# A change to a kernel

A Trainium2 kernel in raw Bass. Each change is traced through the code before it is run; then its result is given, and at the end why.

## The inputs

From the reference program:

~~~python
kernel_name = 'mk_gnn_resnorm_d2_gnn_r8_43d098'
~~~

The reference program's inputs, by name, type and shape:

~~~text
x: float32 [6250, 128]
src: int32 [100000]
dst: int32 [100000]
edge_attr_64: float32 [100000, 64]
edge_weight: float32 [100000]
L0_gnn_Wm: float32 [257, 128]
L0_gnn_bm: float32 [128]
L0_gnn_W1: float32 [256, 128]
L0_gnn_b1: float32 [128]
L0_gnn_W2: float32 [128, 128]
L0_gnn_b2: float32 [128]
L1_gnn_node_att_W: float32 [3, 128, 128]
L1_gnn_rel_att_W: float32 [3, 128, 128]
L1_gnn_rel_att_W1: float32 [3, 64, 128]
L1_gnn_rel_att_b1: float32 [3, 128]
L1_gnn_rel_att_W2: float32 [3, 128]
L1_gnn_rel_att_b2: float32 [3]
L1_gnn_node_fc_W: float32 [128, 128]
L1_gnn_node_fc_b: float32 [128]
L1_gnn_edge_fc_W: float32 [64, 64]
L1_gnn_edge_fc_b: float32 [64]
L1_gnn_out_fc_W: float32 [256, 128]
L1_gnn_out_fc_b: float32 [128]
L1_gnn_gate_W: float32 [128, 1]
L1_gnn_gate_b: float32 [1]
~~~

## The kernel

This version passes the check below. Parts that the changes do not touch are left out, as marked.

~~~python
from contextlib import ExitStack
import concourse.bass as bass
from concourse import mybir
F32 = mybir.dt.float32
I32 = mybir.dt.int32
BF16 = mybir.dt.bfloat16
F32R = mybir.dt.float32r
ALU = mybir.AluOpType
ACT = mybir.ActivationFunctionType
X = mybir.AxisListType.X
P = 128
N, E, D, DE, M = 6250, 100000, 128, 64, 3
# ... lines 13 to 17 left out
GJ = 4
NG = 8
# ... lines 20 to 28 left out
ROOT = float(2.0 ** 50)
PAD_DST = 8191
SRC, DST, ST, FIRST, START = 0, P, 2 * P, 3 * P, 3 * P + 1
TW = 3 * P + 8
EP = 784
EC = EP * P
PG = EP // GJ
G4 = GJ * P
EPS = 1e-5
MINIT = -(-(NT - TAIL * GJ) // IJ)
MAXIT = -(-(NT + -(-N // W) - TAIL * GJ) // IJ)
assert MAXIT * IJ + TAIL * GJ <= JP and NBLK == CB * NCH and NT < PAD_DST
GATE_BANKS = (7, 0, 1, 2, 3, 4)
class Count:
    def __init__(self, eng, sem, base=0):
        self.eng, self.sem, self.base, self.n = eng, sem, base, 0
    def add(self, ins):
        self.n += 1
        ins.then_inc(self.sem, 1)
        return self.n
    def wait(self, n=None):
        self.eng.wait_ge(self.sem, self.base + (self.n if n is None else n))
    def link(self, ins):
        self.add(ins)
        self.wait()
class Semaphores:
    def __init__(self, nc):
        self.nc, self.open, self.ended = nc, [], []
    def __call__(self, *names):
        got = [self.nc.alloc_semaphore(n) for n in names]
        self.open += got
        return got
    def kept(self, *names):
        return [self.nc.alloc_semaphore(n) for n in names]
    def clear_ended(self):
        for s in self.ended:
            self.nc.gpsimd.sem_clear(s)
    def phase_over(self):
        for s in self.ended:
            self.nc.release_semaphore(s)
        self.open, self.ended = [], self.open
def tensors(nc, ctx):
    def sb(name, shape, dt=F32):
        return ctx.enter_context(nc.sbuf_tensor(name, shape, dt))
    t = {}
    t["shift_ident"] = sb("shift_ident", [P, 1 + P])
    t["ident"], t["shift"] = t["shift_ident"][:, 1:1 + P], t["shift_ident"][:, 0:P]
    t["one"] = sb("one", [P, 1])
    t["iota_w"] = sb("iota_w", [P, W])
    t["nit"] = sb("nit", [P, 2], I32)
    t["src_col"] = sb("src_col", [P, JP], I32)
    t["rel_col"] = sb("rel_col", [P, JP])
    t["iota_r"] = sb("iota_r", [P, P])
    t["iota_c"] = sb("iota_c", [P, NBLK])
    t["end_idx"] = sb("end_idx", [P, NBLK], I32)
    t["tile_of_job"] = sb("tile_of_job", [P, JC], I32)
    t["hT"] = sb("hT", [P, ACCW])
    t["has_n"] = sb("has_n", [P, NBLK])
    t["gate_n"] = sb("gate_n", [P, NBLK])
    t["acc"] = sb("acc", [P, 5, ACCW])
    t["gate_col"] = sb("gate_col", [P, M, JP])
    late = Carve(t["src_col"][:, :].bitcast(F32))
    t["wout"], t["outb"], t["gb"] = late((1 + M) * P), late(P), late(1)
    t["banks"] = ctx.enter_context(nc.psum_tensor("banks", [P, 8, 512], F32))
    t["psum"] = [t["banks"][:, i, :] for i in range(8)]
# ... lines 94 to 99 stand in the diff
    def __call__(self, cols, dt=F32, parts=P):
        words = cols if dt in (F32, I32) else -(-cols // 2)
        ap = self.region[0:parts, self.at:self.at + words]
        self.at += words
        assert self.at <= self.region.shape[1], self.at
        return ap if dt == F32 else ap.bitcast(dt)
class RunsInput:
    def __init__(self, nc, ctx, new_sems, t):
        (self.edges_loaded, self.weights_loaded, self.x_loaded, self.out_weights_loaded, self.tables_stored) = new_sems.kept(
            "b_edges_loaded", "b_weights_loaded", "b_x_loaded", "b_out_weights_loaded", "b_tables_stored")
        self.gathered = new_sems.kept(*[f"b_gathered{s}" for s in range(RG)])
        self.ca = ca = region(nc, ctx, "b_region", 8190)
        self.cb = cb = Carve(t["acc"][:, 2:5, :].rearrange("p a b -> p (a b)"))
        self.H = cb(HB * ST16 * P).rearrange("p (k f) -> p k f", f=P)
        self.rows = cb(RG * G4).rearrange("p (s j f) -> p s j f", s=RG, j=GJ)
        self.idx, self.wgt, self.rst = ca(EP, I32), ca(EP), ca(EP)
        self.sideI = ca(4, I32)
        self.weT, self.w1, self.be = ca(2 * DE, parts=DE), ca(M * P, parts=DE), ca(1, parts=DE)
        self.b1, self.w2 = ca(M), ca(M)
        self.wwb = ca(P)
        self.wd, self.w1a, self.w1b, self.w2n = ca(P), ca(P), ca(P), ca(P)
        self.bm, self.hb1 = ca(1), ca(1)
        self.b2r = ca(P)
        ow = Carve(t["gate_col"][:, :, :].rearrange("p a b -> p (a b)"))
        self.att, self.rel = ow(M * P), ow(M * P)
        self.o1, self.o2, self.wout = ow(P), ow(P), ow((1 + M) * P)
    def load_edges(self, sp, i):
        by_part = lambda ap, off: ap[off:off + EC].rearrange("(p k) -> p k", p=P)
        for to, src in ((self.idx, by_part(i["src"], 0)), (self.rst.bitcast(I32), by_part(i["dst"], 1)),
                        (self.sideI[:, 0:2], by_part(i["dst"], 0)[:, 0:2]),
                        (self.sideI[:, 2:4], by_part(i["dst"], 1 + EP)[:, 0:2]), (self.wgt, by_part(i["w"], 0))):
            sp.dma_start(to, src).then_inc(self.edges_loaded, 16)
    def load_feature_weights(self, sp, i):
        for to, src in ((self.wwb, i["ww"].partition_broadcast(P)), (self.weT[:, 0:DE], i["weT"]),
                        (self.weT[:, DE:2 * DE], i["weT"]),
                        (self.w1.rearrange("d (m f) -> d m f", m=M), i["w1"].rearrange("m d f -> d m f")),
                        (self.be, i["be"]), (self.hb1, i["b1"]), (self.b1, i["b1T"]), (self.w2, i["w2T"])):
            sp.dma_start(to, src).then_inc(self.weights_loaded, 16)
    def load_out_weights(self, sp, i):
        for to, src in ((self.att.rearrange("p (m f) -> p m f", m=M), i["attT"].rearrange("m j d -> j m d")),
                        (self.rel.rearrange("p (m f) -> p m f", m=M), i["relT"].rearrange("m j d -> j m d")),
                        (self.o1, i["outW"][0:D, :]), (self.o2, i["outW"][D:2 * D, :])):
            sp.dma_start(to, src).then_inc(self.out_weights_loaded, 16)
    def load_node_weights(self, sp, i):
        for to, src in ((self.wd, i["Wm"][0:D, :]), (self.w1a, i["W1"][0:D, :]), (self.w1b, i["W1"][D:2 * D, :]),
                        (self.w2n, i["W2"]), (self.bm, i["bm"]), (self.b2r, i["b2v"].partition_broadcast(P))):
            sp.dma_start(to, src).then_inc(self.x_loaded, 16)
    def gather(self, pool, d, g, j):
        s, k = g % RG, g * GJ + j
        pool.indirect_dma_start(self.rows[:, s, j, :], None, d["B"],
                                bass.IndirectOffsetOnAxis(self.idx[:, k:k + 1], 0)).then_inc(self.gathered[s], 16)
def phase_tables(nc, new_sems, t, i, d, runs):
    with ExitStack() as ctx:
        (ld, ldw, cst, ch, stt, peS, peR, peT, cpT, pb, bcp) = new_sems("a_loaded", "a_ws_loaded", "a_consts", "a_chain", "a_tiles_stored",
            "a_prefix_done", "a_rows_done", "a_transposed", "a_transposed_copied", "a_b_product", "a_b_copied")
        jr, = new_sems.kept("a_jobs_gathered")
        flat = runs.tables_stored
        ldx = new_sems(*[f"a_x_loaded{c}" for c in range(NCH)])
        bst = new_sems("a_b_even_stored", "a_b_odd_stored")
        accf = t["acc"][:, :, :].rearrange("p a b -> p (a b)")
        ca = cb = Carve(accf)
        v3 = lambda ap, a: ap.rearrange("p (a b) -> p a b", a=a)
        dI = v3(ca(TC * P, I32), TC)
        prevI = v3(ca(TC * P, I32), TC)
        srcI = v3(ca(TC * P, I32), TC)
# ... lines 165 to 182 left out
        bank = t["psum"]
        ident, ones = t["ident"], ca(P)
        block = ctx.enter_context(nc.Block())
        @block.gpsimd
        def _(pool):
# ... lines 188 to 192 left out
            c.add(nc.gpsimd.affine_select(out=ident[:, :], in_=ident[:, :], compare_op=ALU.not_equal, fill=1.0,
                                          base=0, pattern=[[-1, P]], channel_multiplier=1))
            c.add(nc.gpsimd.affine_select(out=upper, in_=ones, compare_op=ALU.is_gt, fill=0.0,
# ... lines 196 to 306 left out
        def _(pe):
# ... lines 308 to 323 left out
            for k in range(TC):
                last = nc.tensor.matmul(bank[2 + k // 4][:, k % 4 * P:k % 4 * P + P],
                                        rec[:, k, START:START + 1].to_broadcast([P, P]), ident[:, :],
# ... lines 327 to 331 left out
            nc.tensor.matmul(bank[0][0:JC, 0:P], base, ident[:, :], start=True, stop=True).then_inc(peT, 1)
            pe.wait_ge(ch, CH_BASE)
            for n, field in enumerate((job[:, :, SRC:SRC + P], rel)):
                for half in range(2):
                    if n:
                        pe.wait_ge(cpT, 2 * n - 1 + half)
                    for k in range(4):
                        last = nc.tensor.matmul(bank[2 + half][:, k * P:(k + 1) * P], field[:, half * 4 + k, :],
                                                ident[:, :], start=True, stop=True)
# ... lines 341 to 346 left out
                    act.wait_ge(bst[c % 2], 16 * (c // 2))
                k = 4 + c % 2 * 2
                nc.scalar.activation(bo[c % 2][:, 0:4 * P], bank[k][:, :], ACT.Copy)
                nc.scalar.activation(bo[c % 2][:, 4 * P:CN], bank[k + 1][:, 0:CN - 4 * P], ACT.Copy).then_inc(bcp, 1)
CH_KM = 12
CH_REC = CH_KM + 3 + 1
CH_TJ = CH_REC + 3 + 2 + JC + 1
CH_BASE = CH_TJ + 8 + 1
def group_bases(nc, ring, eng_type, q, count=GJ):
    at = q % NG * GJ
    _, v = nc.values_load_multi_w_load_instructions(
        ring[0:1, at:at + count], engines=[eng_type], min_val=0, max_val=N,
        skip_runtime_bounds_check_because="the table's entries are held to at most N when it is made")
    return v
def iterations(eng, t):
    return eng.value_load(t["nit"][0:1, 0:1], min_val=MINIT, max_val=MAXIT)
def iterations_but_one(eng, t):
    return eng.value_load(t["nit"][0:1, 1:2], min_val=MINIT - 1, max_val=MAXIT - 1)
def gather_rows(nc, pool, t, table, idx, rows, idx_ready, rows_used, rows_turned, weights_turned, gathered, after_first,
                products_done, scored, spread):
    rest = iterations_but_one(pool, t)
    def gathers(q, part=range(GJ)):
        hold(pool)
        for j in part:
            s = q * GJ + j
            pool.indirect_dma_start(rows[:, s, :], None, table,
                                    bass.IndirectOffsetOnAxis(idx[:, s:s + 1], 0)).then_inc(gathered[q], 16)
    pool.wait_ge(idx_ready, NG)
    for q in range(NG):
        if q in PRODUCTS_BY:
            pool.wait_ge(products_done, PRODUCTS_BY[q])
        if q in TURNED_BY:
            pool.wait_ge(rows_turned, TURNED_BY[q] + NG)
        gathers(q)
        if q == 0:
            after_first()
    with pool.Fori(0, rest) as it:
        for q in range(NG):
            pool.wait_ge(rows_turned, it * NG + (NG + q - LAG + 1 + NG))
            pool.wait_ge(idx_ready, it * NG + (NG + q + 1))
            pool.wait_ge(rows_used, it * NG + (NG + q + 1))
            gathers(q, range(0, GJ // 2))
            pool.wait_ge(weights_turned, it * NG + (NG + q - LAGW + 1 + NG))
            gathers(q, range(GJ // 2, GJ))
    for q in range(TAIL):
        pool.wait_ge(idx_ready, rest * NG + (NG + q + 1))
        pool.wait_ge(rows_used, rest * NG + (NG + q + 1))
        gathers(q)
RG = 6
LAG = 3
PRODUCTS_BY = {2: 4, 3: 8, 4: 13}
TURNED_BY = {5: 1, 6: 2, 7: 3}
LAGW = 6
ST16 = 16
LASTST = 4
AHEAD = 3
HB = 3
LEASH = 4
LOOKS_FROM = 12
NE = 8
NEC = -(-PG // NE)
UNITS = PG // 2
UC = NE // 2
assert PG == 2 * UNITS and NE == 2 * UC
MARK_AT, SEL_AT, COUNT_AT, STEP = 2, 0, 7, 2
# ... lines 412 to 417 stand in the diff
def phase_runs(nc, new_sems, t, i, d, runs):
    with ExitStack() as ctx:
        (pre, pre2, ch, ex, flg, hse, tm, ra, dt, gc, ohd, sel, cnt, has, fxi, fxd, enT, enc, enb,
         hr, hrc, gd, h1, h1c, h2, h2d, xbd, owp, owc, ows) = new_sems(*["b_" + n for n in (
                "fold_product", "fold_copied", "chain", "extra_chain", "flag_rows",
                "setup_done", "mlp_product", "relu_done", "dots_done", "gates_copied", "owner_marked",
                "owner_rows", "owner_counted", "counts_shifted", "fix_index", "fix_done",
                "end_turned", "end_scanned", "end_turned_back", "has_rows", "has_copied", "part_done", "hidden",
                "hidden_copied", "hidden_out", "hidden_out_taken", "x_biased", "out_product", "out_copied",
                "out_stored")])
        fg, fsc = new_sems.kept("b_fix_gathered", "b_fix_stored")
        ld, wld, xl, owl, gat = (runs.edges_loaded, runs.weights_loaded, runs.x_loaded, runs.out_weights_loaded, runs.gathered)
        hst = new_sems(*[f"b_runs_stored{s}" for s in range(HB)])
        eld = new_sems("b_even_features_loaded", "b_odd_features_loaded")
        gst = new_sems(*[f"b_gates_stored{s}" for s in range(2)])
        ca, cb, rows, H = runs.ca, runs.cb, runs.rows, runs.H
        other = Carve(t["gate_col"][:, :, :].rearrange("p a b -> p (a b)"))
        rt = [[c(2 * G4) for _ in range(M)] for c in (cb, other)]
        wgt, rst, dF = runs.wgt, runs.rst, ca(EP + 1)
        dI = rst.bitcast(I32)
        ea = cb(2 * UC * G4).rearrange("p (s e) -> p s e", s=2 * UC)
        gout = [cb(G4) for _ in range(2)]
        wf, w2m = ca(M * P), ca(M * (W + 1))
        weT, w1, be, b1, w2, wwb, sideI = runs.weT, runs.w1, runs.be, runs.b1, runs.w2, runs.wwb, runs.sideI
        bf = ca(M)
        side = ca(4)
        mine = ca(NBLK), ca(NBLK)
        later = ca(P)
        oh = [ca(P) for _ in range(2)]
        scr = ca(EP)
        cp = ca(2 * NBLK).rearrange("p (a b) -> p a b", a=2)
        cross, pen, single, fix = ca(1), ca(1), ca(1), ca(1)
        fixI = ca(1, I32)
        penrow, crossrow = ca(P), ca(P)
        total, prev = ca(NBLK), ca(NBLK)
        ctot, inn, fixrows, fixed = ca(P), ca(P), ca(P), ca(P)
        wd, w1a, w1b, w2n, bm, hb1, b2r = runs.wd, runs.w1a, runs.w1b, runs.w2n, runs.bm, runs.hb1, runs.b2r
        nhb1 = ca(1)
        hrep, G = cb(G4), cb(G4)
        att, rel, o1, o2, wout = runs.att, runs.rel, runs.o1, runs.o2, runs.wout
        xT = t["hT"]
        negH1 = t["acc"][:, 0, :]
        xb = t["acc"][:, 1, 0:NP].rearrange("p (b f) -> p b f", f=P)
        bank, banks = t["psum"], t["banks"]
        ident = t["ident"]
        two = lambda k, a, z: banks[:, k:k + 2, a:z]
        halves = lambda ap: ap.rearrange("p (h e) -> p h e", h=2)
        block = ctx.enter_context(nc.Block())
        LASTR = 2 * EP
        def all_stored(s):
            n = len(range(s, EP // ST16, HB))
            return 16 * (n + LASTST - 1 if (EP // ST16 - 1) % HB == s else n)
        def r_done(k):
            return 2 * k + 3 if k < EP - 1 else LASTR
        @block.gpsimd
        def _(pool):
            for g in range(AHEAD, PG):
                if g >= RG:
                    pool.wait_ge(ch, r_done(4 * (g - RG) + 3))
                u = g // 2
                for j in range(GJ):
                    if u > LEASH and (g % 2, j) == (0, 0):
                        pool.wait_ge(dt, u - 3 if u >= LOOKS_FROM else u - LEASH)
                    if u >= LOOKS_FROM and (g % 2, j) == (0, 2):
                        pool.wait_ge(tm, M * u - 5)
                    if u >= LOOKS_FROM and (g % 2, j) == (1, 1):
                        pool.wait_ge(tm, M * u - 3)
                    if u >= LOOKS_FROM and (g % 2, j) == (1, 3):
                        pool.wait_ge(dt, u - 2)
                    runs.gather(pool, d, g, j)
            new_sems.clear_ended()
            pool.wait_ge(fxi, 1)
            for s in range(HB):
                pool.wait_ge(hst[s], all_stored(s))
            pool.indirect_dma_start(fixrows, None, d["runs"],
                                    bass.IndirectOffsetOnAxis(fixI[:, 0:1], 0)).then_inc(fg, 16)
            pool.wait_ge(fxd, 1)
            pool.indirect_dma_start(d["runs"], bass.IndirectOffsetOnAxis(fixI[:, 0:1], 0), fixed, None
                                    ).then_inc(fsc, 16)
            pool.wait_ge(fsc, 16)
        @block.sync
        def _(sp):
            sp.wait_ge(owc, 1)
            sp.dma_start(d["wout"], wout).then_inc(ows, 16)
            for b in range(EP // ST16):
                s = b % HB
                steps = ST16 if b < EP // ST16 - 1 else ST16 // LASTST
                for a in range(0, ST16, steps):
                    sp.wait_ge(ch, r_done(ST16 * b + a + steps - 1))
                    sp.dma_start(d["runs"][0:EC, :].rearrange("(p k) f -> p k f", p=P)
                                 [:, ST16 * b + a:ST16 * b + a + steps, :],
                                 H[:, s * ST16 + a:s * ST16 + a + steps, :]).then_inc(hst[s], 16)
                if b == 1:
                    sp.wait_ge(runs.tables_stored, (1 + 1 + 1 + GJ + 1) * 16)
                    sp.dma_start(xb.rearrange("p b f -> p (b f)"), i["xrow"]).then_inc(xl, 16)
            for s in range(HB):
                sp.wait_ge(hst[s], all_stored(s))
            sp.wait_ge(xl, 7 * 16)
        @block.tensor
        def _(pe):
            pe.wait_ge(wld, 8 * 16)
            nc.tensor.matmul(bank[0][:, 0:M * P], weT, w1, start=True, stop=True)
            for m in range(M):
                last = nc.tensor.matmul(bank[1][:, m:m + 1], w1[:, m * P:(m + 1) * P], be, start=True, stop=True)
            last.then_inc(pre, 1)
            pe.wait_ge(flg, 1)
            nc.tensor.matmul(bank[2][:, 0:P], cross.to_broadcast([P, P]), ident[:, :], start=True, stop=True)
            nc.tensor.matmul(bank[2][:, P:2 * P], pen.to_broadcast([P, P]), ident[:, :], start=True, stop=True
                             ).then_inc(pre, 1)
            pe.wait_ge(owl, 4 * 16)
            for k in range(M):
                nc.tensor.matmul(bank[3][:, 0:P], att[:, k * P:(k + 1) * P], o1, start=(k == 0), stop=(k == M - 1))
            for m in range(M):
                last = nc.tensor.matmul(bank[3][:, (1 + m) * P:(2 + m) * P], rel[:, m * P:(m + 1) * P], o2,
                                        start=True, stop=True)
# ... lines 533 to 542 stand in the diff
                        last = nc.tensor.matmul(bank[4 + n % 2 * 2 + h][:, :],
                                                wf[h * DE:(h + 1) * DE, m * P:(m + 1) * P],
# ... lines 545 to 550 stand in the diff
                for h in range(2):
                    for m in range(M):
                        col = m * (W + 1) + 1 - h
                        last = nc.tensor.matmul(bank[3][m * W:(m + 1) * W, :], w2m[:, col:col + W],
                                                rt[u % 2][m][:, h * G4:(h + 1) * G4], start=(h == 0), stop=(h == 1))
                last.then_inc(dt, 1)
            def owner_rows(b):
                pe.wait_ge(ohd, b + 1)
                if b:
                    pe.wait_ge(cnt, b)
                nc.tensor.matmul(bank[1][:, 0:EP // 2], oh[b % 2], dF[:, 0:EP // 2], start=True, stop=True)
                nc.tensor.matmul(bank[2][:, 0:EP // 2 + 1], oh[b % 2], dF[:, EP // 2:EP + 1], start=True, stop=True
                                 ).then_inc(sel, 1)
            def hidden_out(c):
                z, n = widths(c)
                pe.wait_ge(h1c, c + 1)
                for k in range(z):
                    last = nc.tensor.matmul(bank[0][:, k * P:(k + 1) * P], negH1[:, c * G4 + k * P:c * G4 + (k + 1) * P],
                                            w2n, start=True, stop=True)
                last.then_inc(h2, 1)
            def shifted_counts():
                pe.wait_ge(cnt, NBLK)
                view = bank[0][:, 0:2 * NBLK].rearrange("p (a b) -> p a b", a=2)
                nc.tensor.matmul(view, t["shift"], cp, start=True, stop=True)
                nc.tensor.matmul(bank[0][0:1, 2 * NBLK:4 * NBLK], ident[:, P - 1:P], cp, start=True, stop=True
                                 ).then_inc(has, 1)
            def node_part(c):
                z, n = widths(c)
                if c == 0:
                    pe.wait_ge(xl, 7 * 16)
                    pe.wait_ge(has, 2)
                else:
                    pe.wait_ge(h2d, c)
                    pe.wait_ge(gd, c)
                for k in range(z):
                    nc.tensor.matmul(bank[0][:, k * P:(k + 1) * P],
                                     t["has_n"][:, 4 * c + k:4 * c + k + 1].to_broadcast([P, P]), ident[:, :],
                                     start=True, stop=True)
                nc.tensor.matmul(bank[1][:, 0:n], wd, xT[:, c * G4:c * G4 + n], start=True, stop=True).then_inc(hr, 1)
            def hidden_part(c):
                z, n = widths(c)
                pe.wait_ge(gd, c + 1)
                if c:
                    pe.wait_ge(h1c, c)
                nc.tensor.matmul(bank[2][:, 0:n], w1a, xT[:, c * G4:c * G4 + n], start=True, stop=False)
# ... lines 596 to 601 stand in the diff
                    dots(g // 2)
                b, off = divmod(g - SEL_AT, STEP)
                if 0 <= b < NBLK and off == 0:
                    owner_rows(b)
                if g == SHIFT_AT:
                    shifted_counts()
                c, off = divmod(g - PART_PE, PART_STEP)
                if 0 <= c < NC4 and off == 0:
                    node_part(c)
                if 0 <= c < NC4 and off == 2:
                    hidden_part(c)
                if 0 <= c < NC4 and off == 4:
                    hidden_out(c)
            pe.wait_ge(ch, LASTR)
            nc.tensor.transpose(bank[0][:, 0:P], H[:, (EP - 1) % (HB * ST16), :], ident[:, :]).then_inc(enT, 1)
            pe.wait_ge(enc, 1)
            nc.tensor.transpose(bank[1][:, 0:P], inn, ident[:, :]).then_inc(enb, 1)
        @block.scalar
        def _(act):
            def load(k):
                s = k % 2
                act.dma_start(ea[:, s * UC:(s + 1) * UC, :].rearrange("p s e -> p (s e)"), i["ea8"][k, :, :]
                              ).then_inc(eld[s], 16)
            load(0)
            load(1)
            act.wait_ge(pre2, 1)
            def relus(u):
                for m in range(M):
                    n = M * u + m
                    act.wait_ge(tm, n + 1)
                    if m == 0 and u >= 2:
                        act.wait_ge(dt, u - 1)
                    nc.scalar.activation(rt[u % 2][m].rearrange("p (h e) -> p h e", h=2),
                                         two(4 + n % 2 * 2, 0, G4), ACT.Relu, bias=bf[:, m:m + 1]).then_inc(ra, 1)
            def store(u):
                act.wait_ge(gc, u + 1)
                to = d["gates"][2 * u * GJ:2 * (u + 1) * GJ, :].rearrange("(h t) (m e) -> h m t e", h=2, m=M)
                for h in range(2):
                    act.dma_start(to[h], gout[u % 2][h:h + (M - 1) * W + 1:W, :].rearrange("m (t e) -> m t e", t=GJ)
                                  ).then_inc(gst[u % 2], 16)
            act.wait_ge(owp, 1)
            nc.scalar.activation(wout, bank[3][:, :], ACT.Copy, scale=1.0 / 3.0).then_inc(owc, 1)
            relus(0)
            act.wait_ge(ows, 16)
            for g in range(PG):
                u = g // 2
                if g % 2 == 0:
                    if u + 1 < UNITS:
                        relus(u + 1)
                    act.wait_ge(dt, u + 1)
                    if u >= 2:
                        act.wait_ge(gst[u % 2], 32 * (u // 2))
                    nc.scalar.activation(gout[u % 2][0:M * W, :], bank[3][0:M * W, :], ACT.Copy).then_inc(gc, 1)
                    k, at = divmod(u + 1, UC)
                    if at == UC - 1 and k + 2 < NEC:
                        load(k + 2)
                    if u:
                        store(u - 1)
                c, off = divmod(g - PART_PE, PART_STEP)
                if 0 <= c < NC4 and off == 0:
                    z, n = widths(c)
                    act.wait_ge(hr, c + 1)
                    if c:
                        act.wait_ge(gd, c)
                    nc.scalar.activation(hrep[:, 0:n], bank[0][:, 0:n], ACT.Copy).then_inc(hrc, 1)
# ... lines 667 to 675 left out
        def _(dve):
# ... lines 677 to 709 left out
            def extra(g):
# ... lines 711 to 718 left out
                k, off = divmod(g - PART_DVE, PART_STEP)
# ... lines 720 to 778 left out
            def less_hidden(k):
# ... lines 780 to 783 left out
                nc.vector.tensor_tensor(v, v, blocks_view(bank[0], 0, z), ALU.subtract).then_inc(h2d, 1)
# ... lines 785 to 802 left out
def phase_nodes0(nc, new_sems, t, i, d):
    with ExitStack() as ctx:
# ... lines 805 to 829 left out
        bank, banks = t["psum"], t["banks"]
        OUT = [bank[3], bank[7]]
        H = banks[:, 5:7, 0:2 * (P + 1)].rearrange("p a (b f) -> p a b f", f=P + 1)
        ident = t["ident"]
# ... lines 834 to 870 left out
        def _(pe):
            pe.wait_ge(wld, 5 * 16)
            def turn_rows(c):
# ... lines 874 to 877 left out
                for k in range(z):
                    last = nc.tensor.transpose(bank[c % 2][:, k * P:(k + 1) * P], ends[:, 4 * c + k, :], ident[:, :])
# ... lines 880 to 895 left out
            def turn_x1(c):
# ... lines 897 to 900 left out
                for k in range(z):
                    last = nc.tensor.transpose(bank[4][:, k * P:(k + 1) * P], x1[c % 2][:, k, :], ident[:, :])
# ... lines 903 to 912 left out
            def turn_gates(*which):
                for s, b in enumerate(GATE_BANKS):
                    if b in which:
                        for k in range(4):
                            nc.tensor.transpose(bank[b][:, k * P:(k + 1) * P], jg[:, s % 2 * 4 + k, s // 2, :], ident[:, :])
# ... lines 918 to 970 left out
        def _(dve):
# ... lines 972 to 1004 left out
            def copy_h_rows(c):
# ... lines 1006 to 1009 left out
                to = hrow[c % 2].rearrange("p (a b f) -> p a b f", a=2, f=P)
                gate = t["gate_n"][:, 4 * c:4 * c + z]
                if z == 4:
                    nc.vector.tensor_copy(gate.rearrange("p (a b) -> p a b", a=2), H[:, :, :, P])
                    last = nc.vector.tensor_tensor(to, H[:, :, :, 0:P],
                                                   fcbr.unsqueeze(1).unsqueeze(1).to_broadcast([P, 2, 2, P]), ALU.add)
                else:
                    nc.vector.tensor_copy(gate, H[:, 0, 0:z, P])
                    last = nc.vector.tensor_tensor(to[:, 0, 0:z, :], H[:, 0, 0:z, 0:P],
# ... lines 1019 to 1033 left out
def phase_edges(nc, new_sems, t, i, d):
    with ExitStack() as ctx:
        (zero, idxr, tp, hc, wn, sT, pn, mn, sl, lkp, vv, rf, ex, fa, pt, wt, bw, ohs, res, pwl, owl, rpd, hcp, hcc, gsd, ug, ad, sc, ch) = new_sems(
# ... lines 1037 to 1065 left out
        bank, banks = t["psum"], t["banks"]
        TURNED, SCORES, WEIGHTS, BOUNDS = bank[0], bank[1], bank[2], bank[3]
        ident, one = t["ident"], t["one"]
# ... lines 1069 to 1074 left out
        CREDIT = NG
        LEAD = 4
        half = NG // 2
        assert TAIL == half
        def over_groups(eng, body):
            for q in range(-LEAD, 0):
                body(0, q, NG)
            last = iterations_but_one(eng, t)
            with eng.Fori(0, last) as it:
                for q in range(NG):
                    body(it, q, NG + NG)
            for q in range(NG + TAIL):
                body(last, q, NG + TAIL)
        def lap(q):
            return q // NG + 1
        @block.gpsimd
        def _(pool):
            def credit():
                for n, (s, per) in enumerate([(hc, 1), (tp, 1), (wn, 1), (sT, 1), (pn, 1), (mn, 1), (sl, 1), (vv, 1),
                                              (rf, 1), (ex, 1), (fa, 1), (pt, 1), (wt, 1), (bw, 1), (ug, 1), (ad, GJ)]):
                    nc.gpsimd.memset(start[:, n:n + 1], 0.0).then_inc(s, per * CREDIT)
            gather_rows(nc, pool, t, d["h"], idx, rows, idxr, ug, tp, pt, gat, credit, hcp, sT, vv)
            new_sems.clear_ended()
        @block.sync
        def _(sp):
            sp.dma_start(gb2, i["b2"].partition_broadcast(P)).then_inc(pwl, 16)
            sp.dma_start(fc, i["fc"]).then_inc(pwl, 16)
            sp.dma_start(fcb, i["fcb"]).then_inc(pwl, 16)
            sp.dma_start(links[:, 0:2 * JP], d["link"].partition_broadcast(P)).then_inc(lk, 16)
            nit = iterations(sp, t)
            def load_rel(it, h):
                sp.wait_ge(rf, it * NG + (half * (h + 1) - NG + CREDIT))
                hold(sp)
                sp.dma_start(relr[:, half * h:half * (h + 1), :].rearrange("p s e -> p (s e)"),
                             d["rel"][:, bass.ds(it * (NG * P) + half * h * P, half * P)].unsqueeze(1)
                             .to_broadcast([GJ, W, half * P])).then_inc(rl[h], 16)
            def load_bases(it, k):
                sp.wait_ge(ad, it * (NG * GJ) + (2 * (k + 1) - NG + CREDIT) * GJ)
                hold(sp)
                sp.dma_start(bases[0:1, 2 * k * GJ:2 * (k + 1) * GJ],
                             d["base"].rearrange("(a n) -> a n", a=1)[:, bass.ds(it * IJ + 2 * k * GJ, 2 * GJ)]
                             ).then_inc(bl[k], 16)
            with sp.Fori(0, nit) as it:
                for h in range(2):
                    load_rel(it, h)
                    load_bases(it, 2 * h)
                    load_bases(it, 2 * h + 1)
            load_rel(nit, 0)
            load_bases(nit, 0)
            load_bases(nit, 1)
            sp.wait_ge(rl[0], nit * 16 + 16)
            sp.wait_ge(rl[1], nit * 16)
            for k in range(NG // 2):
                sp.wait_ge(bl[k], nit * 16 + (16 if k < TAIL // 2 else 0))
            sp.wait_ge(idxr, nit * NG + TAIL)
            hold(sp)
            sp.dma_start(t["wout"], d["wout"]).then_inc(owl, 16)
            sp.dma_start(t["outb"], i["outb"].partition_broadcast(P)).then_inc(owl, 16)
            sp.dma_start(t["gb"], i["gb"].partition_broadcast(P)).then_inc(owl, 16)
            sp.wait_ge(owl, 3 * 16)
        @block.tensor
        def _(pe):
            pe.wait_ge(pwl, 3 * 16)
            for c in range(NC4):
                z, n = widths(c)
                if c >= 2:
                    pe.wait_ge(hcc, c - 1)
                nc.tensor.matmul(bank[5 + c % 2][:, 0:n], fc, t["hT"][:, c * G4:c * G4 + n], start=True, stop=True
# ... lines 1143 to 1178 stand in the diff
                for k in range(1 + M):
                    last = nc.tensor.matmul(Z[q % 2][k * W:(k + 1) * W, :], one[:, 0:1].to_broadcast([P, W]),
                                            wts[q % 2][:, :, k, :], start=True, stop=True)
                last.then_inc(ug, 1)
            def group(it, q, end):
                if q + 4 < end:
                    turn_rows(it, q + 4)
                if 0 <= q + 3 < end:
                    scores(it, q + 3)
                if 0 <= q + 2 < end:
                    spread(it, q + 2)
                if 0 <= q + 1 < end:
                    turn_weights(it, q + 1)
                if q >= 0:
                    sums(it, q)
            over_groups(pe, group)
        @block.scalar
        def _(act):
            act.wait_ge(pwl, 3 * 16)
            for s, b in enumerate(GATE_BANKS):
                m, half = s // 2, s % 2
                nc.scalar.activation(t["gate_col"][:, m, half * 512:half * 512 + 512], bank[b][:, :], ACT.Sigmoid,
                                     bias=gb2[:, m:m + 1]).then_inc(gsd, 1)
            for c in range(NC4):
                z, n = widths(c)
                act.wait_ge(hcp, c + 1)
                nc.scalar.activation(t["hT"][:, c * G4:c * G4 + n], bank[5 + c % 2][:, 0:n], ACT.Identity, bias=fcb
                                     ).then_inc(hcc, 1)
            act.wait_ge(gsd, 2 * M)
            act.wait_ge(hcc, NC4)
            nc.scalar.activation(t["gate_col"][:, :, :], t["gate_col"][:, :, :], ACT.Exp).then_inc(gsd, 1)
            act.wait_ge(lk, 16)
            act.wait_ge(zero, 2)
            def copy_rows(it, q):
                act.wait_ge(tp, it * NG + (q + 1 + CREDIT))
                act.wait_ge(sT, it * NG + (q - 2 + 1 + CREDIT))
                nc.scalar.activation(hs[q % 2], TURNED, ACT.Copy, scale=-1.0).then_inc(hc, 1)
            def windows(it, q):
                act.wait_ge(bl[q % NG // 2], it * 16 + 16 * lap(q))
                hold(act)
                base = group_bases(nc, bases, mybir.EngineType.Activation, q)
                act.wait_ge(sT, it * NG + (q - 2 + 1 + CREDIT))
                hold(act)
                for j in range(GJ):
                    last = nc.scalar.activation(win[q % 2][:, j * W:(j + 1) * W], t["hT"][:, bass.ds(base[j], W)],
                                                ACT.Copy)
                last.then_inc(wn, 1)
            def link_values(it, q):
                act.wait_ge(rf, it * NG + (q - 2 + 1 + CREDIT))
                act.wait_ge(fa, it * NG + (q - 2 + 1 + CREDIT))
                nc.scalar.activation(lnk[q % 2], links[:, bass.ds(it * (NG * 8) + q * 8, 9)], ACT.Copy
                                     ).then_inc(lkp, 1)
            def rescale(it, q):
                act.wait_ge(bl[q % NG // 2], it * 16 + 16 * lap(q))
                hold(act)
                base = group_bases(nc, bases, mybir.EngineType.Activation, q, 1)
                act.wait_ge(fa, it * NG + (q + 1 + CREDIT))
                act.wait_ge(ad, it * (NG * GJ) + (q + CREDIT) * GJ)
                w = acc[0:W, 4, bass.ds(base[0], 1)]
                nc.scalar.activation(w, w, ACT.Copy, scale=fac[q % 4][0:W, :]).then_inc(res, 1)
                w = acc[:, 0, bass.ds(base[0], 1)]
                nc.scalar.activation(w, w, ACT.Copy, scale=fac[q % 4]).then_inc(res, 1)
            def penalty(it, q):
                s = q % NG
                act.wait_ge(rl[s // (NG // 2)], it * 16 + 16 * lap(q))
                act.wait_ge(mn, it * NG + (q - 2 + 1 + CREDIT))
                nc.scalar.activation(pen[q % 2], relr[:, s, :], ACT.Square, bias=wneg, scale=ROOT).then_inc(pn, 1)
            def copy_weights(it, q):
                act.wait_ge(pt, it * NG + (q + 1 + CREDIT))
                act.wait_ge(ug, it * NG + (q - 2 + 1 + CREDIT))
                nc.scalar.activation(wts[q % 2][:, :, 0, :], WEIGHTS[:, 0:P].rearrange("p (j w) -> p j w", j=GJ),
                                     ACT.Copy).then_inc(wt, 1)
            def weigh(it, q):
                act.wait_ge(rf, it * NG + (q + 1 + CREDIT))
                act.wait_ge(pt, it * NG + (q - 2 + 1 + CREDIT))
                nc.scalar.activation(PT[q % 2], low[q % 2], ACT.Exp, bias=ref[q % 2], scale=-1.0).then_inc(ex, 1)
                act.wait_ge(lkp, it * NG + (q + 1))
                nc.scalar.activation(rp[q % 2], lnk[q % 2][:, 0:1], ACT.Identity, bias=vals[(q - 1) % 2][:, 7:8]
                                     ).then_inc(rpd, 1)
                act.wait_ge(rpd, it * NG + (q + 1))
                nc.scalar.activation(fac[q % 4], rp[q % 2], ACT.Exp, bias=vals[q % 2][:, 0:1], scale=-1.0
# ... lines 1260 to 1275 left out
        def _(dve):
# ... lines 1277 to 1296 left out
            def lowest(it, q):
# ... lines 1298 to 1301 left out
                dve.wait_ge(rf, it * NG + (q - 2 + 1 + CREDIT))
                hold(dve)
                nc.vector.tensor_tensor_reduce(low[q % 2], pen[q % 2], SCORES[:, 0:P], 1.0, BIG * 0.5,
                                               ALU.add, ALU.min, vals[q % 2][:, 8:9]).then_inc(mn, 1)
# ... lines 1306 to 1322 left out
            def references(it, q):
# ... lines 1324 to 1327 left out
                dve.wait_ge(rf, it * NG + (q - 1 + 1 + CREDIT))
                dve.wait_ge(lkp, it * NG + (q + 1))
                cc.add(nc.vector.tensor_scalar(selpen[a], sel[a], -BIG, BIG, ALU.mult, ALU.add))
                cc.link(nc.vector.tensor_tensor_scan(fwd, lnk[a][:, 0:8], BOUNDS[:, 0:8], vals[b][:, 7:8],
# ... lines 1332 to 1335 left out
                nc.vector.tensor_tensor_reduce(selpen[a], vals[a], selpen[a], 1.0, BIG * 0.5, ALU.add, ALU.min,
                                               ref[a]).then_inc(rf, 1)
            two_bases = []
            def add_windows(it, q):
# ... lines 1340 to 1347 left out
                for j in range(GJ):
                    if j:
                        dve.wait_ge(ad, at + j)
                    w = acc[:, :, bass.ds(base[j], W)]
                    nc.vector.tensor_tensor(w, w, UZ[q % 2][:, :, j, :], ALU.add).then_inc(ad, 1)
# ... lines 1353 to 1372 left out
def phase_nodes1(nc, new_sems, t, i, d, out):
    with ExitStack() as ctx:
# ... lines 1375 to 1394 left out
        bank = t["psum"]
        ident = t["ident"]
# ... lines 1397 to 1442 left out
        def _(pe):
# ... lines 1444 to 1455 left out
            def turn_sums(to, a, z):
                for b in range(a, z):
                    last = nc.tensor.matmul(to[:, K * b:K * (b + 1)], acc[:, 4, b * P:(b + 1) * P], ident[:, 0:P:W],
# ... lines 1459 to 1520 left out
        def _(dve):
# ... lines 1522 to 1538 left out
            def join(c):
                z, n = widths(c)
                dve.wait_ge(bi, c + 1)
                for k in range(1, K):
                    to, before = sA[c % 2], done if k > 1 else None
                    done = []
                    for b in range(z):
                        if before:
                            h_.wait(before[b])
                        last = nc.vector.scalar_tensor_tensor(to[:, b, :], bank_of(c, b, k), rz[:, 4 * c + b, k:k + 1],
                                                              to[:, b, :], ALU.mult, ALU.add)
# ... lines 1550 to 1634 left out
~~~

## The check

Each version is built for the chip and then run in the instruction-level simulator with its race detector on. The run must end, and the outputs must be finite and agree with the reference within bounds. A version can fail by a data race, a semaphore race, a deadlock, NaN or inf, wrong values, a read of memory that it has not written, or a refusal by the build. The simulator fills memory that was never written with NaN and refuses most reads of bytes that still belong to an earlier tile.

## Change 1, to the kernel above

~~~diff
--- before.py
+++ after.py
@@ -94,6 +94,10 @@
     return t
 def region(nc, ctx, name, words):
     return Carve(ctx.enter_context(nc.sbuf_tensor(name, [P, words], F32))[:, :])
+def idle_products(nc, t, to, n):
+    halves = t["ident"].bitcast(BF16)
+    for _ in range(n):
+        nc.tensor.matmul(to, halves[:, 0:P], halves[:, 0:2 * P], start=True, stop=True)
 class Carve:
     def __init__(self, region):
         self.region, self.at = region, 0
@@ -412,6 +416,8 @@
 SHIFT_AT, HAS_AT = 100, 105
 PART_PE, PART_DVE, PART_STEP = 104, 108, 5
 NC4 = -(-NBLK // 4)
+PARTS_END = PART_DVE + PART_STEP * (NC4 - 1) + 6
+IDLE_RUNS, IDLE_EDGES = 4, 2
 def widths(c):
     z = min(4, NBLK - 4 * c)
     return z, z * P
@@ -533,10 +539,15 @@
             last.then_inc(owp, 1)
             pe.wait_ge(pre2, 1)
             pe.wait_ge(owc, 1)
+            def fill(u):
+                if 2 * u < SHIFT_AT - 2 or 2 * u > PARTS_END + 4:
+                    idle_products(nc, t, bank[0][:, 0:2 * P], IDLE_RUNS)
             def mlp(u):
                 pe.wait_ge(eld[u // UC % 2], 16 * (u // UC // 2 + 1))
                 for m in range(M):
                     n = M * u + m
+                    if m == 2:
+                        fill(u)
                     if n >= 2:
                         pe.wait_ge(ra, n - 1)
                     for h in range(2):
@@ -545,6 +556,7 @@
                                                 ea[h * DE:(h + 1) * DE, u % (2 * UC), :], start=True, stop=True)
                     last.then_inc(tm, 1)
             def dots(u):
+                fill(u)
                 pe.wait_ge(ra, 3 * (u + 1))
                 if u:
                     pe.wait_ge(gc, u)
@@ -596,6 +608,8 @@
                 nc.tensor.matmul(bank[2][:, 0:n], w1b, G[:, 0:n], start=False, stop=True).then_inc(h1, 1)
             mlp(0)
             for g in range(PG):
+                if g == PARTS_END:
+                    pe.wait_ge(h2d, NC4)
                 if g % 2 == 0:
                     if g // 2 + 1 < UNITS:
                         mlp(g // 2 + 1)
@@ -1143,36 +1157,43 @@
                                  ).then_inc(hcp, 1)
             pe.wait_ge(hcc, NC4)
             pe.wait_ge(gsd, 2 * M)
+            def fill(to):
+                idle_products(nc, t, to[:, 0:2 * P], IDLE_EDGES)
             def turn_rows(it, q):
                 s = q % NG
+                pe.wait_ge(hc, it * NG + (q - 1 + 1 + CREDIT))
+                fill(TURNED)
                 pe.wait_ge(gat[s], it * 64 + 64 * lap(q))
-                pe.wait_ge(hc, it * NG + (q - 1 + 1 + CREDIT))
                 for j in range(GJ):
                     last = nc.tensor.transpose(TURNED[:, j * P:(j + 1) * P], rows[:, s * GJ + j, :], ident[:, :])
                 last.then_inc(tp, 1)
             def scores(it, q):
+                pe.wait_ge(mn, it * NG + (q - 1 + 1 + CREDIT))
+                fill(SCORES)
                 pe.wait_ge(hc, it * NG + (q + 1 + CREDIT))
                 pe.wait_ge(wn, it * NG + (q + 1 + CREDIT))
-                pe.wait_ge(mn, it * NG + (q - 1 + 1 + CREDIT))
                 for j in range(GJ):
                     last = nc.tensor.matmul(SCORES[j * W:(j + 1) * W, 0:P], win[q % 2][:, j * W:(j + 1) * W],
                                             hs[q % 2][:, j * P:(j + 1) * P], start=True, stop=True)
                 last.then_inc(sT, 1)
             def spread(it, q):
+                pe.wait_ge(rf, it * NG + (q - 1 + 1 + CREDIT))
+                fill(BOUNDS)
                 pe.wait_ge(mn, it * NG + (q + 1 + CREDIT))
                 pe.wait_ge(sl, it * NG + (q + 1 + CREDIT))
-                pe.wait_ge(rf, it * NG + (q - 1 + 1 + CREDIT))
                 nc.tensor.matmul(BOUNDS[:, 0:8], vals[q % 2][:, 8:9].to_broadcast([P, P]), sel[q % 2][:, 0:8],
                                  start=True, stop=True).then_inc(vv, 1)
             def turn_weights(it, q):
+                pe.wait_ge(wt, it * NG + (q - 1 + 1 + CREDIT))
+                fill(WEIGHTS)
                 pe.wait_ge(ex, it * NG + (q + 1 + CREDIT))
-                pe.wait_ge(wt, it * NG + (q - 1 + 1 + CREDIT))
                 nc.tensor.transpose(WEIGHTS[:, 0:P], PT[q % 2], ident[:, :]).then_inc(pt, 1)
             def sums(it, q):
                 s = q % NG
+                pe.wait_ge(ad, it * (NG * GJ) + (q - 2 + 1 + CREDIT) * GJ)
+                fill(bank[5 + q % 2 * 2])
                 pe.wait_ge(wt, it * NG + (q + 1 + CREDIT))
                 pe.wait_ge(bw, it * NG + (q + 1 + CREDIT))
-                pe.wait_ge(ad, it * (NG * GJ) + (q - 2 + 1 + CREDIT) * GJ)
                 for j in range(GJ):
                     nc.tensor.matmul(U[q % 2][:, :, j, :], rows[:, s * GJ + j, :], wts[q % 2][:, j, :, :],
                                      start=True, stop=True)
~~~

### Trace

1. The hunks in order.
- `idle_products`: `n` matmuls with `halves = t["ident"].bitcast(BF16)`, operands `halves[:, 0:P]` and `halves[:, 0:2 * P]`, `start=True, stop=True`, no semaphore.
- New constants `PARTS_END`, `IDLE_RUNS = 4`, `IDLE_EDGES = 2`.
- `phase_runs`: `fill(u)` writes `bank[0][:, 0:256]`, called in `mlp` at `m == 2` and at the head of `dots`.
- `pe.wait_ge(h2d, NC4)` at `g == PARTS_END`.
- `phase_edges`: `fill(to)` writes columns 0:256 of TURNED (bank 0), SCORES (1), BOUNDS (3), WEIGHTS (2) and `bank[5 + q % 2 * 2]` (5 or 7). One wait of each function moves in front of its fill. No wait is removed.

2. Are the operands legal? `ident` is `shift_ident[:, 1:1 + P]`, 128 fp32 at byte offset 4. As bf16 it is [128, 256], aligned to 2 bytes. The stationary operand is [128, 128] and the moving one [128, 256], both bf16 in SBUF. The output is [128, 256] fp32, 1 KiB, inside one 2 KiB bank. No SBUF or PSUM space is added.

3. Who writes the operand bytes, and are the products finite? `affine_select(out=ident[:, :], ... fill=1.0 ...)` writes them in `phase_tables`, two phases before at most, and that phase's matmuls already read `ident[:, :]`. The word 0x3F800000 splits into bf16 0 and 1.0; a zero word gives two zeros. Each output is 0 or 1.

4. Constants. `PG = 784 // 4 = 196`, `UNITS = 98`. NBLK is in the omitted lines; 6250 nodes in blocks of 128 give 49, and `PRODUCTS_BY` topping at 13 agrees with `NC4 = 13`. `PARTS_END = 108 + 5 * 12 + 6 = 174`. `fill(u)` is active for `2u < 98` (u = 0..48) or `2u > 178` (u = 90..97).

5. First fill, in `mlp(0)`: is bank 0 free? It holds `weT @ w1` in columns 0:384, signalled by `pre`. The fill stands after `pe.wait_ge(pre2, 1)`, the semaphore named "fold_copied". The reader's lines (677 to 709) are left out. The printed lines show that `mlp` reads `wf` and `relus` reads `bf` with only `pre2` to cover them, so `pre2` follows the copies out of banks 0 and 1. That wait covers the overwrite.

6. Early window, by hand. At even g the loop runs `mlp(g // 2 + 1)` then `dots(g // 2)`. g = 0: `mlp(1)` and `dots(0)` fill. g = 94: `mlp(48)` and `dots(47)` fill. g = 96: `mlp(49)` does not (98 < 98 is false), `dots(48)` does. `shifted_counts` writes bank 0 at g = 100, later on the same queue. The Trainium skill, page "TensorE: Matmul & The Clock Gate", states that matmuls start and end in program order, so the fills land first. `owner_rows` uses banks 1 and 2, `mlp` banks 4 to 7, `dots` bank 3. No other engine's printed line touches bank 0 before g = 100.

7. Late window. `node_part(12)` runs at g = 164, `hidden_out(12)` at g = 168. The first late fill is `mlp(90)` at g = 178; `dots(89)` has 178 > 178 false; `dots(90)` fills at g = 180. Readers of bank 0: `less_hidden` (`.then_inc(h2d, 1)`), covered directly by `pe.wait_ge(h2d, 13)` at g = 174; and ACT's copy into `hrep` (`hrc`) for c = 12, which must already precede `hidden_out(12)` writing the same columns at g = 168, through `pe.wait_ge(gd, c + 1)` in `hidden_part`. The readers of the shifted counts are behind `pe.wait_ge(has, 2)`. All are ordered before g = 178.

8. Can the new `h2d` wait hang? The DVE must reach `less_hidden(12)` with only PE work issued before g = 174. The schedule in `extra` is left out. From the printed lines: `node_part(c)` at g = 104 + 5c waits `h2d >= c`, so `less_hidden(11)` is reachable with PE at g = 164, and `h2d` reaches 12 there. One step later `less_hidden(12)` needs `hidden_out(12)` (g = 168) and falls five groups on, reachable with PE near g = 169. The DVE's gathers for group g' wait at most `dt >= u - 2` and `tm >= 3u - 3`, with u = g' // 2. Even for g' = 174, u = 87: `dt >= 85`, and PE has finished `dots(86)` at g = 172, giving 87; `tm >= 258` against `mlp(87)` giving 264. The value 13 equals the number of parts, so no later increment can meet it in its place.

9. The end of the phase: the transpose into `bank[0][:, 0:P]` follows the last fill, `dots(97)` at g = 194, in PE order.

10. `phase_edges`, prologue. Banks 0 to 4 and 7 hold gates, 5 and 6 the products. `pe.wait_ge(hcc, NC4)` and `pe.wait_ge(gsd, 2 * M)` precede every fill, so ACT's reads are over.

11. TURNED. `copy_rows(q)` reads it and raises `hc`, credited with 8. `turn_rows(0, 0)` waits `hc >= 8`, met by the credit; `turn_rows(0, 1)` waits 9, the copy of group 0; `turn_rows(it, 11)` waits `8 * it + 19`, the copy of group `8 * it + 10`. The fill follows that wait, and four transposes rewrite columns 0:512 before `tp`.

12. SCORES, BOUNDS, WEIGHTS. `lowest` reads `SCORES[:, 0:P]` and raises `mn`; the wait `q + CREDIT` is group q − 1's reduce. The four score matmuls on partitions `j * W` rewrite columns 0:128 with `start=True`. `references` scans `BOUNDS[:, 0:8]` through `cc.link` and ends in `rf`, waited first. `copy_weights` reads `WEIGHTS[:, 0:P]` and raises `wt`, waited first. Do U or Z share these four banks? Their definition is left out. `UZ[q % 2][:, :, j, :]` matches `acc[:, :, ds(W)]`, five planes of four jobs by 32 columns, 640 words, more than one bank per parity; banks 4 to 7 hold two such sets.

13. `sums`. The fill writes bank 5 for even q, 7 for odd, so pairs (4, 5) and (6, 7). The wait `ad >= (q - 1 + 8) * 4` at q = 2 is 36: credit 32 plus the four adds of group 0, the last readers of that parity. U fills four planes, 512 words, the first bank; Z is the fifth plane, 128 columns of the second, and `Z[q % 2][k * W:(k + 1) * W, :]` for k = 0..3 rewrites all 128 partitions with `start=True`. The Trainium skill, page "PSUM — Partial Sum Buffer", states that such a matmul clears written-bits per bank and quadrant and then overwrites; no accumulation group is open in any filled bank, so nothing adds onto the filler. Columns 128:256 hold unread filler.

14. Do the reordered waits hang? Each function waits on the same set of conditions before its real matmuls, and the fills wait on nothing, so progress is unchanged.

15. Weighing. No fault follows from the printed lines. The riskiest new access is `fill(bank[5 + q % 2 * 2])`, closed by `pe.wait_ge(ad, it * (NG * GJ) + (q - 2 + 1 + CREDIT) * GJ)`; next are the late fills of bank 0, closed by `pe.wait_ge(h2d, NC4)`. The filler is overwritten before each read. The forecast is a pass.

Verdict before the run: it passes the check (chance of passing: 85 in 100).

### Result

The version passed the check. It also gave the right result on a Trainium2 chip.

## Why change 1 passed

A near version failed with a data race:

~~~text
PsumBankConflict: PSUM bank conflict (core 0): DVE READ(banks) and the earlier PE WRITE(banks) both use PSUM bank 3, partitions 0-31, and nothing orders them: the earlier instruction is PE instruction #2252 and engine DVE is only synchronized with PE instructions through #2238.
Prior Instruction I-12316 :  PE Matmult out=[dt.float32@banks_set+1664:[[4096, 128], [1, 256]]] in=[dt.bfloat16@shift_ident_set+2:[[258, 128], [1, 256]], dt.bfloat16@shift_ident_set+2:[[258, 128], [1, 128]]] start_tensor_calc=True stop_tensor_calc=True tile_size=(128, 128) tile_position=(0, 0) 
[cut]
~~~

From that version to this one:

~~~diff
--- before.py
+++ after.py
@@ -1158,15 +1158,19 @@
             pe.wait_ge(hcc, NC4)
             pe.wait_ge(gsd, 2 * M)
+            def fill(to):
+                idle_products(nc, t, to[:, 0:2 * P], IDLE_EDGES)
             def turn_rows(it, q):
                 s = q % NG
+                pe.wait_ge(hc, it * NG + (q - 1 + 1 + CREDIT))
+                fill(TURNED)
                 pe.wait_ge(gat[s], it * 64 + 64 * lap(q))
-                pe.wait_ge(hc, it * NG + (q - 1 + 1 + CREDIT))
                 for j in range(GJ):
                     last = nc.tensor.transpose(TURNED[:, j * P:(j + 1) * P], rows[:, s * GJ + j, :], ident[:, :])
                 last.then_inc(tp, 1)
             def scores(it, q):
+                pe.wait_ge(mn, it * NG + (q - 1 + 1 + CREDIT))
+                fill(SCORES)
                 pe.wait_ge(hc, it * NG + (q + 1 + CREDIT))
                 pe.wait_ge(wn, it * NG + (q + 1 + CREDIT))
-                pe.wait_ge(mn, it * NG + (q - 1 + 1 + CREDIT))
                 for j in range(GJ):
                     last = nc.tensor.matmul(SCORES[j * W:(j + 1) * W, 0:P], win[q % 2][:, j * W:(j + 1) * W],
@@ -1174,18 +1178,21 @@
                 last.then_inc(sT, 1)
             def spread(it, q):
+                pe.wait_ge(rf, it * NG + (q - 1 + 1 + CREDIT))
+                fill(BOUNDS)
                 pe.wait_ge(mn, it * NG + (q + 1 + CREDIT))
                 pe.wait_ge(sl, it * NG + (q + 1 + CREDIT))
-                pe.wait_ge(rf, it * NG + (q - 1 + 1 + CREDIT))
                 nc.tensor.matmul(BOUNDS[:, 0:8], vals[q % 2][:, 8:9].to_broadcast([P, P]), sel[q % 2][:, 0:8],
                                  start=True, stop=True).then_inc(vv, 1)
             def turn_weights(it, q):
+                pe.wait_ge(wt, it * NG + (q - 1 + 1 + CREDIT))
+                fill(WEIGHTS)
                 pe.wait_ge(ex, it * NG + (q + 1 + CREDIT))
-                pe.wait_ge(wt, it * NG + (q - 1 + 1 + CREDIT))
                 nc.tensor.transpose(WEIGHTS[:, 0:P], PT[q % 2], ident[:, :]).then_inc(pt, 1)
             def sums(it, q):
                 s = q % NG
+                pe.wait_ge(ad, it * (NG * GJ) + (q - 2 + 1 + CREDIT) * GJ)
+                fill(bank[5 + q % 2 * 2])
                 pe.wait_ge(wt, it * NG + (q + 1 + CREDIT))
                 pe.wait_ge(bw, it * NG + (q + 1 + CREDIT))
-                pe.wait_ge(ad, it * (NG * GJ) + (q - 2 + 1 + CREDIT) * GJ)
                 for j in range(GJ):
                     nc.tensor.matmul(U[q % 2][:, :, j, :], rows[:, s * GJ + j, :], wts[q % 2][:, j, :, :],
@@ -1195,21 +1202,14 @@
                                             wts[q % 2][:, :, k, :], start=True, stop=True)
                 last.then_inc(ug, 1)
-            def fill():
-                idle_products(nc, t, BOUNDS[:, P:3 * P], IDLE_EDGES)
             def group(it, q, end):
                 if q + 4 < end:
-                    fill()
                     turn_rows(it, q + 4)
                 if 0 <= q + 3 < end:
-                    fill()
                     scores(it, q + 3)
                 if 0 <= q + 2 < end:
-                    fill()
                     spread(it, q + 2)
                 if 0 <= q + 1 < end:
-                    fill()
                     turn_weights(it, q + 1)
                 if q >= 0:
-                    fill()
                     sums(it, q)
             over_groups(pe, group)
~~~

The fragile place is PSUM bank 3 in `phase_edges`. The rule comes from the message and from the Trainium skill, page "PSUM — Partial Sum Buffer": two engines on one bank and quadrant must be ordered, even at disjoint columns.

In `phase_edges` the near version sent every filler to `BOUNDS[:, P:3 * P]`. The write `I-12316` starts at `+1664` = 3 × 512 + 128 and spans 256 columns, which is that slice. The DVE reader is not named; the only printed DVE read of bank 3 in this phase is the scan of `BOUNDS[:, 0:8]` in `references`. The `fill()` calls before `turn_weights` and `sums`, and those before the next group's `turn_rows`, `scores` and `spread`, came after the `spread` matmul that raises `vv` and ahead of the next wait on `rf`, so a wait on `vv` could not cover them. The message does not say which of them it reports. The message fits: DVE is synchronized through #2238, the write is #2252.

The passing version keeps the same scan. There `fill(BOUNDS)` stands only in `spread`, after `pe.wait_ge(rf, it * NG + (q - 1 + 1 + CREDIT))`, which marks the previous group's scan as finished, and before the matmul carrying `.then_inc(vv, 1)`. Matmuls end in program order, so that increment covers the filler too; the DVE's wait on `vv` is not among the printed lines of `references`. The other four fills have the same shape: release wait, filler, signalling matmul. For `sums` the banks of U and Z are not printed.

The near version on a chip: not run.

The trace in hindsight. Steps 11 to 13 decided it, placing each fill behind its bank's release wait; step 12's `rf` wait guards the bank the near version broke. Step 15 ranked the `sums` fill riskiest and the trace never stated the bank-wide collision rule.

Step 3 is false in "two phases before at most": in the printed order `phase_edges` comes three phases after `phase_tables` (`phase_runs`, `phase_nodes0`, `phase_edges`).

Steps 4 (NBLK), 5 (`pre2`), 7 (`gd`), 8 (the DVE schedule), 12 and 13 (W, the layout of U and Z) rested on left-out lines or inference. The pass settles that the `h2d` wait is met and that no filler reaches an output; it does not print the U and Z layout.

To carry over. When filler matmuls are added to keep TensorE busy, check each target by PSUM bank and quadrant, not by column: where another engine reads that bank and quadrant, the filler must come after a wait or barrier that ends the previous read there, and no later than the matmul increment or barrier that releases the next reader.
